# A change to a kernel

A Trainium2 kernel in raw Bass. Each change is traced through the code before it is run; then its result is given, and at the end why.

## The inputs

From the reference program:

~~~python
kernel_name = 'mk_xattn_seq_d2_seqx_r4_8bc5f0'
~~~

The reference program's inputs, by name, type and shape:

~~~text
x: float32 [16, 112, 256]
ctx_768: float32 [16, 375, 192]
L0_xattn_ln1_g: float32 [4, 256]
L0_xattn_ln1_b: float32 [4, 256]
L0_xattn_w_qkv: float32 [4, 256, 3072]
L0_xattn_w_sa_o: float32 [4, 1024, 256]
L0_xattn_b_sa_o: float32 [4, 256]
L0_xattn_ln2_g: float32 [4, 256]
L0_xattn_ln2_b: float32 [4, 256]
L0_xattn_w_q: float32 [4, 256, 1024]
L0_xattn_w_kv: float32 [4, 192, 2048]
L0_xattn_w_ca_o: float32 [4, 1024, 256]
L0_xattn_b_ca_o: float32 [4, 256]
L0_xattn_ln3_g: float32 [4, 256]
L0_xattn_ln3_b: float32 [4, 256]
L0_xattn_w_ff1: float32 [4, 256, 1024]
L0_xattn_b_ff1: float32 [4, 1024]
L0_xattn_w_ff2: float32 [4, 1024, 256]
L0_xattn_b_ff2: float32 [4, 256]
L1_xattn_W_proj: float32 [192, 256]
L1_xattn_b_proj: float32 [256]
L1_xattn_g_state: float32 [256]
L1_xattn_beta_state: float32 [256]
L1_xattn_g_input: float32 [256]
L1_xattn_beta_input: float32 [256]
L1_xattn_g_out: float32 [256]
L1_xattn_beta_out: float32 [256]
L1_xattn_W_u: float32 [512, 256]
L1_xattn_b_u: float32 [256]
L1_xattn_W_r: float32 [512, 256]
L1_xattn_b_r: float32 [256]
L1_xattn_W_n: float32 [512, 256]
L1_xattn_b_n: float32 [256]
~~~

## The kernel

This version passes the check below. Parts that the changes do not touch are left out, as marked.

~~~python
import concourse.bass as bass
from concourse import mybir
from contextlib import ExitStack
INPUTS = ['x', 'ctx_768',
          'L0_xattn_ln1_g', 'L0_xattn_ln1_b', 'L0_xattn_w_qkv', 'L0_xattn_w_sa_o', 'L0_xattn_b_sa_o',
          'L0_xattn_ln2_g', 'L0_xattn_ln2_b', 'L0_xattn_w_q', 'L0_xattn_w_kv', 'L0_xattn_w_ca_o', 'L0_xattn_b_ca_o',
          'L0_xattn_ln3_g', 'L0_xattn_ln3_b', 'L0_xattn_w_ff1', 'L0_xattn_b_ff1', 'L0_xattn_w_ff2', 'L0_xattn_b_ff2',
          'L1_xattn_W_proj', 'L1_xattn_b_proj', 'L1_xattn_g_state', 'L1_xattn_beta_state',
          'L1_xattn_g_input', 'L1_xattn_beta_input', 'L1_xattn_g_out', 'L1_xattn_beta_out',
          'L1_xattn_W_u', 'L1_xattn_b_u', 'L1_xattn_W_r', 'L1_xattn_b_r', 'L1_xattn_W_n', 'L1_xattn_b_n']
def xattn_stack_kernel(nc, x, ctx_768, ln1_g, ln1_b, w_qkv, w_sa_o, b_sa_o, ln2_g, ln2_b, w_q, w_kv, w_ca_o, b_ca_o,
                       ln3_g, ln3_b, w_ff1, b_ff1, w_ff2, b_ff2, W_proj, b_proj, g_state, beta_state,
                       g_input, beta_input, g_out, beta_out, W_u, b_u, W_r, b_r, W_n, b_n, out):
    f32 = mybir.dt.float32
    f32r = mybir.dt.float32r
    ALU = mybir.AluOpType
    ACT = mybir.ActivationFunctionType
    AX = mybir.AxisListType
    ds = bass.ds
    B, T, D = x.shape
    S, C = ctx_768.shape[1:]
    L = w_qkv.shape[0]
    INNER = w_q.shape[2]
    DH = 64
    H = INNER // DH
    HP = H // 2
    SP = S + S % 2
    KT = 3
    KC = S // KT
    CL = C - 128
    PAIRS = B // 2
    T2 = 2 * T
    BLK = 1024
    SLOTS = 4
    ROUNDS = B // 4
    SCALE = DH ** -0.5
    SCALE_OUT = float(D) ** -0.5
    EPS = 1e-5
    PHASES = 3
    SA_J, CA_J, FF_J, L1_J = 18, 38, 4, 12
    ctx = ExitStack()
    with ctx:
        def sb(name, shape, dt=f32):
            return ctx.enter_context(nc.sbuf_tensor(name, shape, dt))
        def sem(name):
            return ctx.enter_context(nc.semaphore(name))
        X = sb("X", [T, B, D])
        WH = sb("WH", [128, 8 * BLK], f32r)
        WL = sb("WL", [128, 8 * BLK], f32r)
# ... lines 50 to 60 left out
        qT = sb("qT", [128, HP, T2])
        kz = sb("kz", [128, HP, 2, T2])
        V = sb("V", [128, 2, KT * INNER])
        qhh = sb("qhh", [128, 2, 2, T], f32r)
        qzl = sb("qzl", [128, 2, 2, T], f32r)
        KS = sb("KS", [128, 2, 2, SP], f32r)
        CT = sb("CT", [128, 2, 3, SP], f32r)
        P = sb("P", [T, 2, 4 * T])
        PT = sb("PT", [128, 2, 4 * T])
# ... lines 70 to 74 left out
        nb = sb("nb", [T, 2, 4])
        O = sb("O", [128, 2, 8 * DH])
# ... lines 77 to 81 left out
        OB = sb("OB", [T, L * PHASES, D])
        hcols = sb("hcols", [128, 4])
        LNV = 2 * L + 2
        FF_V = 6 * LNV
# ... lines 86 to 105 left out
        GO = O[0:T, 0, :].rearrange("p (v d) -> p v d", v=2)
        BP = O[0:KC, 1, 0:D]
# ... lines 108 to 111 left out
        def bank(name):
            return ctx.enter_context(nc.psum_tensor(name, [128, 512], f32))
        PJ = [bank(f"proj{i}") for i in range(2)]
        SC = [bank(f"scores{i}") for i in range(2)]
        TR = [bank(f"probsT{i}") for i in range(2)]
        OA = [bank(f"attn{i}") for i in range(2)]
        ctx_banks = [(SC[0], TR[0]), (SC[1], TR[1]), (OA[0], PJ[0]), (OA[1], PJ[1])]
        ctxT = nc.dram_tensor("ctxT_scratch", (B, 128, 3 * SP), f32).ap()
# ... lines 120 to 138 left out
        def group(prefix, names, pairs=()):
            return {**{n: sem(f"{prefix}_{n}") for n in names},
                    **{n: [sem(f"{prefix}_{n}{i}") for i in range(2)] for n in pairs}}
        sa = group("sa", ["qk_ready", "v_ready", "s_ready", "nb_ready", "exp_done", "t_ready", "o_ready",
                          "ot_ready", "ot_high", "y_ready", "dve_step"], ["pj_done", "pt_done", "o_done", "y_done"])
        ca = group("ca", ["q_ready", "v_ready", "k_high", "s_ready", "nb_ready", "exp_done", "t_ready", "o_ready",
                          "ot_ready", "ot_high", "y_ready", "dve_step", "qz_done"],
                   ["pj_done", "pt_done", "o_done", "y_done", "k_ready"])
# ... lines 147 to 152 left out
        PRIME = 1
# ... lines 154 to 158 left out
            def __init__(self, eng, s, base, per):
                self.eng, self.s, self.base, self.per, self.n = eng, s, base, per, 0
            def __call__(self, ins, before_aggr=False):
                self.n += 1
                ins.then_inc(self.s, 1)
                self.eng.wait_ge(self.s, self.base + self.n)
                if before_aggr:
                    nc.vector.tensor_copy(spare[:, :], mhalf[0:T, 0:1])
            def close(self):
                assert self.n == self.per, (self.n, self.per)
        def rows_of(w, k, c0, n):
            return lambda lay, h: w[ds(lay, 1), k * 128 + 64 * h:k * 128 + 64 * h + 64, c0:c0 + n].rearrange(
                "l p n -> (l p) n")
        def tiles_of(w, k0, n=4):
            return lambda lay, h: w[ds(lay, 1), k0 * 128:(k0 + n) * 128, :].rearrange(
                "l (k p) n -> p (l k) n", p=128)[64 * h:64 * h + 64]
        def last_rows_of(w, c0, n):
            return lambda lay, h: w[ds(lay, 1), 128:128 + CL, c0:c0 + n].rearrange("l p n -> (l p) n")
        SA_BLOCKS = [(2, rows_of(w_qkv, 0, INNER, BLK)), (4, rows_of(w_qkv, 0, 2 * INNER, BLK)),
# ... lines 178 to 180 left out
        CA_BLOCKS = [(0, rows_of(w_q, 0, 0, BLK)), (1, rows_of(w_q, 1, 0, BLK)),
# ... lines 182 to 184 left out
        FF_BLOCKS = [(0, rows_of(w_ff1, 0, 0, BLK)), (1, rows_of(w_ff1, 1, 0, BLK)),
# ... lines 186 to 190 left out
        PER_LAYER = len(SA_BLOCKS) + len(CA_BLOCKS) + len(FF_BLOCKS)
        SHARED = {"sa": (2, 3, 4, 5), "ca": (14, 15), "ff": (16, 17, 18, 19)}
        LAYER_BLOCKS = SA_BLOCKS + CA_BLOCKS + FF_BLOCKS
# ... lines 194 to 208 left out
        def loads(n, lay):
            return 32 * (lay * (PER_LAYER // SLOTS) + n // SLOTS + 1)
        def split_until(n, lay):
            return PRIME + lay * (PER_LAYER // SLOTS) + n // SLOTS + 1
        def highs(n, lay):
            return 2 * (lay * PER_LAYER + n + 1)
        def wcol(blk, off, n):
            return slice(blk * BLK + off, blk * BLK + off + n)
# ... lines 217 to 219 left out
            def load_block(n, cols_n, src, done_before):
                sp.wait_ge(w_split[n % SLOTS], done_before)
                for h in (1, 0):
                    dst = stage[64 * h:64 * h + 64, n % SLOTS, 0:cols_n]
                    a = src(h)
                    if len(a.shape) == 3:
                        dst = dst.rearrange("p (k n) -> p k n", k=a.shape[1])
                    sp.dma_start(dst, a).then_inc(stage_in[n % SLOTS], 16)
# ... lines 228 to 245 left out
            def load_ctx(pair, b):
                sp.dma_start(CT[:, b, :, :].rearrange("p a s -> p (a s)").bitcast(f32),
                             ctxT[ds(2 * pair + b, 1), :, :].rearrange("o p n -> p (o n)")).then_inc(ctx_in[b], 16)
# ... lines 249 to 276 left out
        def _(pool):
# ... lines 278 to 289 left out
            def split_block(n, blk, cols_n, loaded, high, before):
                pool.wait_ge(stage_in[n % SLOTS], loaded)
                pool.wait_ge(w_split[(n - 1) % SLOTS], before)
                half = min(cols_n, BLK // 2)
                for c in range(0, cols_n, half):
                    nc.gpsimd.tensor_tensor(WH[:, wcol(blk, c, half)], stage[:, n % SLOTS, c:c + half],
                                            zeros[:, 0:half], ALU.add).then_inc(w_high, 1)
                pool.wait_ge(w_high, high)
                nc.gpsimd.tensor_tensor(WL[:, wcol(blk, 0, cols_n)], stage[:, n % SLOTS, 0:cols_n],
                                        WH[:, wcol(blk, 0, cols_n)].bitcast(f32), ALU.subtract) \
                    .then_inc(w_split[n % SLOTS], 1)
            def layer_blocks(blocks, lay, powers):
                pool.wait_ge(ln_rstd, powers)
                for n in blocks:
                    for s, v in last_use(n, lay):
                        pool.wait_ge(s, PRIME + v)
                    split_block(n, LAYER_BLOCKS[n][0], BLK, loads(n, lay), highs(n, lay),
                                split_until(n - 1, lay))
            def power(event, src, dst, ready, done, per=1):
                pool.wait_ge(ready, event)
                nc.gpsimd.tensor_tensor(dst, src, mhalf[0:T, 0:2], ALU.pow).then_inc(done, 1)
            power(1, vare[:, :], rstd[:, :], ln_var, ln_rstd)
            with pool.Fori(0, L) as lay:
# ... lines 313 to 318 left out
                with pool.Fori(0, PAIRS) as pair:
                    pool.wait_ge(w_split[13 % SLOTS], split_until(13, lay))
                    it = lay * PAIRS + pair
                    pool.wait_ge(ca["qz_done"], PRIME + it * (12 * HP))
                    pool.wait_ge(ln_rstd, lay * (PHASES * PAIRS) + PAIRS + pair + 1)
                    power(lay * (PHASES * PAIRS) + PAIRS + pair + 2, vare[:, :], rstd[:, :], ln_var, ln_rstd)
                    pool.wait_ge(ln_rstd, lay * (PHASES * PAIRS) + PAIRS + pair + 2)
                    for hp in range(2 * HP):
# ... lines 327 to 330 left out
                        if hp >= 2:
                            pool.wait_ge(ca["s_ready"], it * (2 * H) + 2 * hp - 2)
                        pool.wait_ge(ca["qz_done"], PRIME + it * (12 * HP) + 6 * hp)
                        for to in (0, 1):
                            for a in range(2):
                                r0 = 64 * (a ^ to)
                                nc.gpsimd.tensor_tensor(qhh[r0:r0 + 64, hp % 2, a, :],
                                                        qT[64 * a:64 * a + 64, h2, b * T:(b + 1) * T],
                                                        zeros[64 * a:64 * a + 64, 0:T], ALU.add).then_inc(ca["qz_done"], 1)
                        pool.wait_ge(ca["qz_done"], PRIME + it * (12 * HP) + 6 * hp + 4)
                        for a in range(2):
                            src = qT[64 * a:64 * a + 64, h2, b * T:(b + 1) * T]
                            nc.gpsimd.tensor_tensor(qzl[64 * a:64 * a + 64, hp % 2, a, :], src,
                                                    qhh[64 * a:64 * a + 64, hp % 2, a, :].bitcast(f32),
                                                    ALU.subtract).then_inc(ca["qz_done"], 1)
                with pool.Fori(0, PAIRS) as pair:
                    pool.wait_ge(ca["qz_done"], PRIME + (lay + 1) * (PAIRS * 12 * HP))
                    pool.wait_ge(ln_rstd, lay * (PHASES * PAIRS) + 2 * PAIRS + pair + 1)
                    power(lay * (PHASES * PAIRS) + 2 * PAIRS + pair + 2, vare[:, :], rstd[:, :], ln_var, ln_rstd)
# ... lines 350 to 367 left out
        def _(pe):
            def three(o, sh, sl, mh, ml, start, stop):
                nc.tensor.matmul(o, sh, mh, start=start, stop=False)
                nc.tensor.matmul(o, sh, ml, start=False, stop=False)
                return nc.tensor.matmul(o, sl, mh, start=False, stop=stop)
            def turn(o, src, n):
                return nc.tensor.transpose(o, src, ident[0:n, 0:n])
            def ln_turn(banks, event, pj=None, j=0):
                for b in range(2):
                    if pj:
                        pj(j + b)
                    pe.wait_ge(ln_xn, event * 2 + b + 1)
                    turn(banks[b][:, 0:T], xn[:, b, 0:128], T)
                    turn(banks[b][:, T:T2], xn[:, b, 128:256], T).then_inc(ln_turned, 1)
            def wait_block(n, lay):
                pe.wait_ge(w_split[n % SLOTS], split_until(n, lay))
# ... lines 384 to 400 left out
            with pe.Fori(0, L) as lay:
                git0 = lay * (PHASES * PAIRS)
                with pe.Fori(0, PAIRS) as pair:
# ... lines 404 to 412 left out
                    def pj(j):
                        pe.wait_ge(sa["pj_done"][j % 2], PRIME + pb + j // 2)
                        return PJ[j % 2]
                    def pj_out(j):
                        pe.wait_ge(sa["pj_done"][j % 2], PRIME + pb + j // 2 + 1)
# ... lines 418 to 426 left out
                    def scores(s):
                        b = s // 4
                        for c in range(2):
                            hp = 2 * (s % 4) + c
                            last = nc.tensor.matmul(SC[s % 2][0:T, c * T2:(c + 1) * T2], qT[:, hp, b * T:(b + 1) * T],
                                                    kz[:, hp, :, b * T:(b + 1) * T], start=True, stop=True)
                        last.then_inc(sa["s_ready"], 1)
# ... lines 434 to 447 left out
                    def turn_out(i, j):
                        o = pj(j)
                        pe.wait_ge(sa["o_done"][i % 2], PRIME + it * 2 + i // 2 + 1)
                        for c in range(4):
                            last = turn(o[:, c * T:(c + 1) * T], O[0:T, i % 2, c * 128:(c + 1) * 128], T)
                        last.then_inc(sa["ot_ready"], 1)
                    def project(b, cs):
                        for c in cs:
                            w = wcol(6, c * D, D)
                            last = three(SC[b][0:T, 0:D], OTh[:, 8 * b + c, :], OTl[:, 8 * b + c, :], WH[:, w], WL[:, w],
                                         c == 0, c == HP - 1)
                        return last
# ... lines 460 to 497 left out
                    turn_out(3, 17)
                    project(0, range(4, HP)).then_inc(sa["y_ready"], 1)
                    pj_out(16)
                    project(1, range(0, 4))
                    pj_out(17)
                    project(1, range(4, HP)).then_inc(sa["y_ready"], 1)
                with pe.Fori(0, PAIRS) as pair:
                    for i in range(2):
# ... lines 506 to 513 left out
                    def pj(j):
                        pe.wait_ge(ca["pj_done"][j % 2], PRIME + pb + j // 2)
                        return PJ[j % 2]
                    def pj_out(j):
                        pe.wait_ge(ca["pj_done"][j % 2], PRIME + pb + j // 2 + 1)
# ... lines 519 to 527 left out
                    def values(b, n):
                        t, c = n // 2, n % 2
                        tt = slice(t * KC, (t + 1) * KC)
                        o = pj(CA_JOBS[("v", b, n)])
                        w, wl = wcol(3, c * 512, 512), wcol(5, c * 512, 512)
                        three(o[0:KC, :], CT[:, b, 0, tt], CT[:, b, 1, tt], WH[:, w], WL[:, w], True, False)
                        nc.tensor.matmul(o[0:KC, :], CT[:, b, 2, tt], WH[:, wl], start=False, stop=False)
                        nc.tensor.matmul(o[0:KC, :], CT[:, b, 2, tt], WL[:, wl], start=False, stop=True) \
                            .then_inc(ca["v_ready"], 1)
                    def keys(hp):
                        b, h2 = hp // HP, hp % HP
                        o = pj(CA_JOBS[("k", hp)])
                        w, wl = wcol(2, h2 * 128, 128), wcol(4, h2 * 128, 128)
                        three(o[:, 0:SP], WH[:, w], WL[:, w], CT[:, b, 0, :], CT[:, b, 1, :], True, False)
                        nc.tensor.matmul(o[:, 0:SP], WH[:, wl], CT[:, b, 2, :], start=False, stop=False)
                        nc.tensor.matmul(o[:, 0:SP], WL[:, wl], CT[:, b, 2, :], start=False, stop=True) \
                            .then_inc(ca["k_ready"][b], 1)
                    def turn_out(i):
                        o = pj(CA_JOBS[("ot", i)])
                        pe.wait_ge(ca["o_done"][i % 2], PRIME + it * 2 + i // 2 + 1)
                        for c in range(4):
                            last = turn(o[:, c * T:(c + 1) * T], O[0:T, i % 2, c * 128:(c + 1) * 128], T)
                        last.then_inc(ca["ot_ready"], 1)
# ... lines 551 to 563 left out
                    def scores(h):
                        hp, a = h // 2, h % 2
                        if h < 2:
                            pe.wait_ge(ca["exp_done"], PRIME + it * (2 * H))
                            pe.wait_ge(ca["y_done"][h], PRIME + it)
                        if a == 0:
                            pe.wait_ge(ca["qz_done"], PRIME + it * (12 * HP) + 6 * hp + 6)
                            pj_out(CA_JOBS[("k", hp)])
                        nc.tensor.matmul(SC[h % 2][0:T, 0:SP], qhh[:, hp % 2, a, :], KS[:, hp % 2, a, :], start=True, stop=False)
                        nc.tensor.matmul(SC[h % 2][0:T, 0:SP], qzl[:, hp % 2, a, :], KS[:, hp % 2, a, :], start=False, stop=True) \
                            .then_inc(ca["s_ready"], 1)
                    def turn_probs(h):
                        pe.wait_ge(ca["exp_done"], PRIME + it * (2 * H) + h + 1)
                        pe.wait_ge(ca["pt_done"][h % 2], PRIME + it * H + h // 2)
                        for t in range(KT):
                            last = turn(TR[h % 2][0:KC, t * T:(t + 1) * T], P[:, h % 2, t * KC:(t + 1) * KC], T)
                        last.then_inc(ca["t_ready"], 1)
# ... lines 581 to 628 left out
                    def pj(j):
                        pe.wait_ge(ff["pj_done"][j % 2], PRIME + pb + j // 2)
                        return PJ[j % 2]
# ... lines 632 to 659 left out
            with pe.Fori(0, PAIRS) as pair:
                pb = pair * (L1_J // 2)
                def pj(j):
                    pe.wait_ge(l1["pj_done"][j % 2], PRIME + pb + j // 2)
                    return PJ[j % 2]
                def pj_out(j):
                    pe.wait_ge(l1["pj_done"][j % 2], PRIME + pb + j // 2 + 1)
# ... lines 667 to 682 left out
                def tokens(b):
                    for n, ts in enumerate(((0, 1), (2,))):
                        o = pj(5 + 2 * b + n)
                        for c, t in enumerate(ts):
                            tt = slice(t * KC, (t + 1) * KC)
                            oc = o[0:KC, c * D:(c + 1) * D]
                            w, wl = wcol(7, 0, D), wcol(0, 0, D)
                            three(oc, CT[:, b, 0, tt], CT[:, b, 1, tt], WH[:, w], WL[:, w], True, False)
                            nc.tensor.matmul(oc, CT[:, b, 2, tt], WH[:, wl], start=False, stop=False)
                            last = nc.tensor.matmul(oc, CT[:, b, 2, tt], WL[:, wl], start=False, stop=True)
                        last.then_inc(l1["tok_ready"], 1)
# ... lines 694 to 718 left out
                o_u = pj(10)
                def gate_half(o, blk, m, h, l, rows):
                    for k in range(2):
                        w = wcol(blk, (rows + k) * D + m * 128, 128)
                        last = three(o[:, m * T2:(m + 1) * T2], WH[:, w], WL[:, w], h[:, k, :], l[:, k, :],
                                     rows == 0 and k == 0, rows == 2 and k == 1)
                    return last
# ... lines 726 to 755 left out
        def _(act):
            def copy(o, i):
                return nc.scalar.activation(o, i, ACT.Copy)
            def affine_done(pj_done, base, j):
                for n in (j, j + 1):
                    act.wait_ge(pj_done[n % 2], PRIME + base + n // 2 + 1)
            def batch(i, u):
                return i * (-4) + (B - 4 + u)
            def load_raw(i, u):
                act.dma_start(craw[u], ctx_768[ds(batch(i, u), 1), :, :].rearrange("o (t p) c -> p (o t) c", p=KC)) \
                    .then_inc(ctx_raw_in[u], 16)
            def ctx_round(i, more):
                for u in range(4):
                    act.wait_ge(ctx_turned, 4 * i + u + 1)
                    act.wait_ge(ctx_stored[u], PRIME + 16 * i)
                    copy(ctx_slots[u][:, 0, 0:S], ctx_banks[u][0][:, 0:S])
                    copy(ctx_slots[u][0:CL, 2, 0:S], ctx_banks[u][1][0:CL, 0:S]).then_inc(ctx_high, 1)
                    if more:
                        load_raw(i + 1, u)
                for u in range(4):
                    act.wait_ge(ctx_split[u], PRIME + i + 1)
                    act.dma_start(ctxT[ds(batch(i, u), 1), :, :].rearrange("o p n -> p (o n)"),
                                  ctx_slots[u].rearrange("p a s -> p (a s)").bitcast(f32)).then_inc(ctx_stored[u], 16)
            for u in range(4):
                load_raw(0, u)
            act.wait_ge(first_affine, 2)
            copy(hTh[:, :, :], hTf[:, :, :]).then_inc(ln_high, 1)
            act.wait_ge(consts_set, 8)
            with act.Fori(0, ROUNDS - 1) as i:
                ctx_round(i, True)
            ctx_round(ROUNDS - 1, False)
            def split_high(blocks, lay):
                for n in blocks:
                    for s, v in last_use(n, lay):
                        act.wait_ge(s, PRIME + v)
                    act.wait_ge(stage_in[n % SLOTS], loads(n, lay))
                    act.wait_ge(w_high, highs(n - 1, lay))
                    copy(WH[:, wcol(LAYER_BLOCKS[n][0], 0, BLK)], stage[:, n % SLOTS, :]).then_inc(w_high, 2)
            with act.Fori(0, L) as lay:
                nc.scalar.activation(warm[:, :], mhalf[:, 0:1], ACT.Exp)
                split_high(SHARED["sa"], lay)
                with act.Fori(0, PAIRS) as pair:
                    it = lay * PAIRS + pair
                    pb = it * (SA_J // 2)
                    for hp in range(HP):
                        act.wait_ge(sa["qk_ready"], it * 8 + hp + 1)
                        o = PJ[hp % 2]
                        copy(qT[:, hp, :], o[:, 0:T2])
                        copy(kz[0:64, hp, 0, :], o[0:64, T2:2 * T2])
                        copy(kz[64:128, hp, 1, :], o[64:128, T2:2 * T2]).then_inc(sa["pj_done"][hp % 2], 1)
                    def out_high(i, j):
                        act.wait_ge(sa["ot_ready"], it * 4 + i + 1)
                        for u in (2, 3):
                            act.wait_ge(ctx_stored[u], PRIME + 16 * ROUNDS)
                        copy(OTh[:, 4 * i:4 * i + 4, :].rearrange("p c t -> p (c t)"), PJ[j % 2][:, 0:4 * T]) \
                            .then_inc(sa["ot_high"], 1)
                    for s in range(11):
                        if s < 8:
                            act.wait_ge(sa["nb_ready"], it * 8 + s + 1)
                            for c in range(4):
                                h = 4 * (s % 4) + c
                                last = nc.scalar.activation(P[:, s % 2, c * T:(c + 1) * T], SC[s % 2][0:T, c * T:(c + 1) * T],
                                                            ACT.Exp, bias=nb[:, s % 2, c:c + 1], scale=SCALE,
                                                            accum_out=rs[:, s // 4, h:h + 1])
                            last.then_inc(sa["exp_done"], 1)
                        if s == 3:
                            affine_done(sa["pj_done"], pb, 12)
                            copy(hTh[:, :, :], hTf[:, :, :]).then_inc(ln_high, 1)
                        if s == 5:
                            out_high(0, 14)
                        if s == 7:
                            out_high(1, 15)
                        if s == 9:
                            out_high(2, 16)
                        if s == 10:
                            out_high(3, 17)
                split_high(SHARED["ca"], lay)
                with act.Fori(0, PAIRS) as pair:
                    it = lay * PAIRS + pair
                    for q in range(4):
                        act.wait_ge(ca["q_ready"], PRIME + it * 4 + q + 1)
                        copy(qT[:, 2 * q:2 * q + 2, :].rearrange("p a t -> p (a t)"), PJ[q % 2][:, 0:2 * T2]) \
                            .then_inc(ca["pj_done"][q % 2], 1)
                    for job in CA_ORDER:
                        if job[0] == "k":
                            hp = job[1]
                            b = hp // HP
                            act.wait_ge(ca["k_ready"][b], PRIME + it * HP + hp % HP + 1)
                            for a in range(2):
                                rows = slice(64 * a, 64 * a + 64)
                                last = copy(KS[rows, hp % 2, a, :], PJ[CA_JOBS[job] % 2][rows, 0:SP])
                            last.then_inc(ca["k_high"], 1)
                        elif job[0] == "ln":
                            affine_done(ca["pj_done"], it * (CA_J // 2), CA_JOBS[job])
                            copy(hTh[:, :, :], hTf[:, :, :]).then_inc(ln_high, 1)
                        elif job[0] == "ot":
                            i = job[1]
                            act.wait_ge(ca["ot_ready"], it * 4 + i + 1)
                            copy(OTh[:, 4 * i:4 * i + 4, :].rearrange("p c t -> p (c t)"),
                                 PJ[CA_JOBS[job] % 2][:, 0:4 * T]).then_inc(ca["ot_high"], 1)
                        elif job[0] == "s":
                            h = job[1]
                            act.wait_ge(ca["nb_ready"], it * (2 * H) + h + 1)
                            nc.scalar.activation(P[:, h % 2, 0:S], SC[h % 2][0:T, 0:S], ACT.Exp,
                                                 bias=nb[:, h % 2, 0:1], scale=SCALE,
                                                 accum_out=rs[:, h // H, h % H:h % H + 1]).then_inc(ca["exp_done"], 1)
                        elif job[0] == "t":
                            h = job[1]
                            act.wait_ge(ca["t_ready"], it * (2 * H) + h + 1)
                            copy(PT[0:KC, h % 2, 0:KT * T], TR[h % 2][0:KC, 0:KT * T]).then_inc(ca["pt_done"][h % 2], 1)
                nc.scalar.activation(warm[:, :], mhalf[:, 0:1], ACT.Gelu)
                split_high(SHARED["ff"], lay)
                with act.Fori(0, PAIRS) as pair:
                    it = lay * PAIRS + pair
# ... lines 870 to 876 left out
                    act.wait_ge(ff["ln_done"], 2 * (it + 1))
                    copy(hTh[:, :, :], hTf[:, :, :]).then_inc(ln_high, 1)
            nc.scalar.activation(warm[:, :], mhalf[:, 0:1], ACT.Exp)
            with act.Fori(0, PAIRS) as pair:
                pb = pair * (L1_J // 2)
                act.wait_ge(ff["dve_step"], L * PAIRS * FF_STEPS)
                copy(xs[:, :, :], X[:, ds(2 * pair, 2), :]).then_inc(l1["xs_done"], 1)
                act.wait_ge(l1["x_ready"], pair + 1)
                copy(xT[:, :, :].rearrange("p k t -> p (k t)"), PJ[0][:, 0:2 * T2]).then_inc(l1["pj_done"][0], 1)
                for j in range(1, 5):
                    b, m = (j - 1) // 2, (j - 1) % 2
# ... lines 888 to 890 left out
                for b in range(2):
                    act.wait_ge(l1["nb_ready"], pair * 2 + b + 1)
                    nc.scalar.activation(P[:, b, 0:S], SC[b][0:T, 0:S], ACT.Exp, bias=nb[:, b, 0:1], scale=SCALE_OUT,
                                         accum_out=rs[:, b, 0:1]).then_inc(l1["exp_done"], 1)
                for b in range(2):
                    act.wait_ge(l1["t_ready"], pair * 2 + b + 1)
                    copy(PT[0:KC, b, 0:KT * T], TR[b][0:KC, 0:KT * T]).then_inc(l1["pt_done"][b], 1)
                act.wait_ge(l1["in_done"], 2 * (pair + 1))
                copy(inTh, inT).then_inc(l1["in_high"], 1)
                for n, (dst, j, c0) in enumerate(((rT, 9, 2), (uT, 10, 0))):
                    act.wait_ge(l1["g_ready"], pair * 3 + n + 1)
# ... lines 902 to 905 left out
                act.wait_ge(l1["ln_done"], 2 * (pair + 1))
                copy(hTh[:, :, :], hTf[:, :, :]).then_inc(ln_high, 1)
                act.wait_ge(l1["g_ready"], pair * 3 + 3)
                for m in range(2):
# ... lines 910 to 913 left out
        def _(dve):
            def ln_stats(step, nxt):
                for b in range(2):
                    last = nc.vector.bn_stats(bst[:, b, :], X[:, ds(2 * nxt + b, 1), :].rearrange("p o d -> p (o d)"))
                step(last, before_aggr=True)
                for b in range(2):
                    last = nc.vector.bn_aggr(mv[:, b, :], bst[:, b, :])
                step(last)
                nc.vector.tensor_scalar(vare[:, :], mv[:, :, 1], EPS, None, ALU.add).then_inc(ln_var, 1)
            def ln_norm(nxt, var_value):
                dve.wait_ge(ln_rstd, var_value)
                for b in range(2):
                    nc.vector.tensor_scalar(xn[:, b, :], X[:, ds(2 * nxt + b, 1), :].rearrange("p o d -> p (o d)"),
                                            mv[:, b, 0:1], rstd[:, b:b + 1], ALU.subtract, ALU.mult).then_inc(ln_xn, 1)
            def ln_affine_to(gcol, banks, done, event):
                for b in range(2):
                    dve.wait_ge(ln_turned, event * 2 + b + 1)
                    for k in range(2):
                        ins = nc.vector.tensor_scalar(hTf[:, k, b * T:(b + 1) * T], banks[b][:, k * T:(k + 1) * T],
                                                      pcol[:, ds(gcol + k, 1)], pcol[:, ds(gcol + LNV + k, 1)],
                                                      ALU.mult, ALU.add)
                    ins.then_inc(done[b], 1)
            def split_low(blocks, lay):
                for n in blocks:
                    c = wcol(LAYER_BLOCKS[n][0], 0, BLK)
                    dve.wait_ge(w_high, highs(n, lay))
                    nc.vector.tensor_tensor(WL[:, c], stage[:, n % SLOTS, :], WH[:, c].bitcast(f32), ALU.subtract) \
                        .then_inc(w_split[n % SLOTS], 1)
            def ln_low_part(event):
                dve.wait_ge(ln_high, event + 1)
                nc.vector.tensor_tensor(hTl[:, :, :], hTf[:, :, :], hTh[:, :, :].bitcast(f32), ALU.subtract) \
                    .then_inc(ln_low, 1)
            def negmax(step, h, src, n, scale):
                step(nc.vector.reduce_max(mx[:, h % 2, 0:n], src, AX.X))
                return nc.vector.tensor_scalar(nb[:, h % 2, 0:n], mx[:, h % 2, 0:n], -scale, None, ALU.mult)
            def normalise(step, i, s, base_step, done):
                step(nc.vector.reciprocal(rinv[:, i % 2, :], rs[:, i // 2, 8 * (i % 2):8 * (i % 2) + 8]))
                nc.vector.tensor_tensor(O[0:T, i % 2, :].rearrange("p (h d) -> p h d", h=8),
                                        OA[i % 2][0:T, :].rearrange("p (h d) -> p h d", h=8),
                                        rinv[:, i % 2, :].unsqueeze(2).broadcast_to([T, 8, DH]),
                                        ALU.mult).then_inc(done, 1)
            def out_low(i, bk, s, pj_done):
                nc.vector.tensor_tensor(OTl[:, 4 * i:4 * i + 4, :].rearrange("p c t -> p (c t)"),
                                        PJ[bk][:, 0:4 * T],
                                        OTh[:, 4 * i:4 * i + 4, :].rearrange("p c t -> p (c t)").bitcast(f32),
                                        ALU.subtract).then_inc(pj_done[bk], 1)
            def residual(step, bt, y, slot, read, added):
                xb = X[:, ds(bt, 1), :].rearrange("p o d -> p (o d)")
                nc.vector.tensor_tensor(xb, y[0:T, 0:D], xb, ALU.add).then_inc(read, 1)
                dve.wait_ge(read, PRIME + added)
                step(nc.vector.tensor_tensor(xb, xb, OB[:, ds(slot, 1), :].rearrange("p o d -> p (o d)"), ALU.add))
# ... lines 965 to 976 left out
            with dve.Fori(0, ROUNDS) as i:
                for u, c in enumerate(ctx_slots):
                    dve.wait_ge(ctx_high, 4 * i + u + 1)
                    nc.vector.tensor_tensor(c[:, 1, 0:S], ctx_banks[u][0][:, 0:S], c[:, 0, 0:S].bitcast(f32), ALU.subtract)
                    nc.vector.tensor_tensor(c[CL:2 * CL, 2, 0:S], ctx_banks[u][1][0:CL, 0:S],
                                            c[0:CL, 2, 0:S].bitcast(f32), ALU.subtract).then_inc(ctx_split[u], 1)
            with dve.Fori(0, L) as lay:
                split_low(SHARED["sa"], lay)
                with dve.Fori(0, PAIRS) as pair:
                    it = lay * PAIRS + pair
                    event = lay * (PHASES * PAIRS) + pair + 1
                    nxt = (pair + 1) % PAIRS
                    gcol = 2 * lay + (pair + 1) // PAIRS * (2 * LNV)
                    step = Steps(dve, sa["dve_step"], it * SA_STEPS, SA_STEPS)
                    def sa_negmax(s):
                        dve.wait_ge(sa["s_ready"], it * 8 + s + 1)
                        negmax(step, s, SC[s % 2][0:T, 0:4 * T].rearrange("p (c t) -> p c t", c=4), 4, SCALE) \
                            .then_inc(sa["nb_ready"], 1)
                    ln_stats(step, nxt)
                    ln_norm(nxt, event + 1)
                    for s in range(2):
                        sa_negmax(s)
                    for n in range(4):
                        j = 8 + n
                        dve.wait_ge(sa["v_ready"], PRIME + it * 4 + n + 1)
                        nc.vector.tensor_copy(V[0:T, n // 2, (n % 2) * 512:(n % 2) * 512 + 512], PJ[j % 2][0:T, :]) \
# ... lines 1003 to 1030 left out
                with dve.Fori(0, PAIRS) as pair:
# ... lines 1032 to 1036 left out
                    ln_stats(step, nxt)
                    ln_norm(nxt, event + 1)
                    for job in CA_ORDER:
                        bk = CA_JOBS.get(job, 0) % 2
                        if job[0] == "v":
                            b, n = job[1], job[2]
                            dve.wait_ge(ca["v_ready"], PRIME + it * 12 + 6 * b + n + 1)
                            vc = (n // 2) * INNER + (n % 2) * 512
                            nc.vector.tensor_copy(V[0:KC, b, vc:vc + 512], PJ[bk][0:KC, :]).then_inc(ca["pj_done"][bk], 1)
                        elif job[0] == "k":
                            hp = job[1]
                            dve.wait_ge(ca["k_high"], it * (2 * HP) + hp + 1)
                            for a in range(2):
                                rows, other = slice(64 * a, 64 * a + 64), slice(64 - 64 * a, 128 - 64 * a)
                                last = nc.vector.tensor_tensor(KS[other, hp % 2, a, :], PJ[bk][rows, 0:SP],
                                                               KS[rows, hp % 2, a, :].bitcast(f32), ALU.subtract)
                            last.then_inc(ca["pj_done"][bk], 1)
                        elif job[0] == "s":
                            h = job[1]
                            dve.wait_ge(ca["s_ready"], it * (2 * H) + h + 1)
                            negmax(step, h, SC[h % 2][0:T, 0:S], 1, SCALE).then_inc(ca["nb_ready"], 1)
                        elif job[0] == "ln":
                            b0 = CA_JOBS[job] % 2
                            ln_affine_to(gcol, (PJ[b0], PJ[1 - b0]), (ca["pj_done"][b0], ca["pj_done"][1 - b0]), event)
                        elif job[0] == "lnlow":
                            ln_low_part(event)
                        elif job[0] == "pv" and job[1] % 8 == 7:
                            i = job[1] // 8
                            dve.wait_ge(ca["o_ready"], it * 4 + i + 1)
                            normalise(step, i, 0, 0, ca["o_done"][i % 2])
# ... lines 1067 to 1074 left out
                with dve.Fori(0, PAIRS) as pair:
# ... lines 1076 to 1081 left out
                    for q in range(4):
                        dve.wait_ge(ff["pj_done"][q % 2], PRIME + it * (FF_J // 2) + q // 2 + 1)
                        step(nc.vector.tensor_copy(Gh[:, 2 * q:2 * q + 2, :], Gf[:, 2 * q:2 * q + 2, :]))
                        nc.vector.tensor_tensor(Gl[:, 2 * q:2 * q + 2, :], Gf[:, 2 * q:2 * q + 2, :],
                                                Gh[:, 2 * q:2 * q + 2, :].bitcast(f32), ALU.subtract).then_inc(ff["g_split"], 1)
                        if q == 0:
                            ln_norm(nxt, event + 1)
# ... lines 1089 to 1094 left out
            with dve.Fori(0, PAIRS) as pair:
# ... lines 1096 to 1098 left out
                for b in range(2):
# ... lines 1100 to 1105 left out
                    if b == 0:
                        for h in range(2):
                            dve.wait_ge(l1["s_ready"], pair * 2 + h + 1)
                            negmax(step, h, SC[h][0:T, 0:S], 1, SCALE_OUT).then_inc(l1["nb_ready"], 1)
                ln_stats(step, (pair + 1) % PAIRS)
                ln_norm((pair + 1) % PAIRS, event + 1)
# ... lines 1112 to 1119 left out
                for b in range(2):
                    nc.vector.tensor_scalar(routed[:, b, :], routed[:, b, :], mv[:, b, 0:1], rstd[:, b:b + 1],
                                            ALU.subtract, ALU.mult).then_inc(l1["norm"], 1)
                for b in range(2):
                    dve.wait_ge(l1["in_ready"], pair * 2 + b + 1)
# ... lines 1125 to 1128 left out
                dve.wait_ge(l1["in_high"], pair + 1)
                nc.vector.tensor_tensor(inTl, inT, inTh.bitcast(f32), ALU.subtract).then_inc(l1["in_low"], 1)
                pb = pair * (L1_J // 2)
                dve.wait_ge(l1["pj_done"][1], PRIME + pb + 9 // 2 + 1)
                step(nc.vector.tensor_scalar(rT, rT, 0.5, 0.5, ALU.mult, ALU.add))
                step(nc.vector.tensor_tensor(rp, rT, hTf[:, :, :], ALU.mult))
                step(nc.vector.tensor_copy(rph, rp))
                nc.vector.tensor_tensor(rpl, rp, rph.bitcast(f32), ALU.subtract).then_inc(l1["rp_split"], 1)
                dve.wait_ge(l1["pj_done"][0], PRIME + pb + 10 // 2 + 1)
                step(nc.vector.tensor_scalar(uT, uT, 0.5, 0.5, ALU.mult, ALU.add))
# ... lines 1139 to 1151 left out
                dve.wait_ge(l1["rstd"], pair * 2 + 2)
                for b in range(2):
                    step(nc.vector.tensor_scalar(yn[:, b, :], yn[:, b, :], mv[:, b, 0:1], rstd[:, b:b + 1],
                                                 ALU.subtract, ALU.mult))
                    step(nc.vector.tensor_tensor(yn[:, b, :], yn[:, b, :], GO[:, 0, :], ALU.mult))
                    dve.wait_ge(l1["y_stored"], PRIME + pair * 32)
                    nc.vector.tensor_tensor(y[:, b, :], yn[:, b, :], GO[:, 1, :], ALU.add).then_inc(l1["y_done"], 1)
                step.close()
def _ca_order():
    order = [("k", 0), ("v", 0, 0), ("v", 0, 1), ("k", 1), ("s", 0), ("s", 1)] + [("v", 0, n) for n in range(2, 6)]
    for s in range(2, 35):
        if s % 2 == 0 and s // 2 + 1 < 16:
            order.append(("k", s // 2 + 1))
        if s - 2 < 32:
            order.append(("t", s - 2))
        if s < 32:
            order.append(("s", s))
        if 0 <= s - 3:
            order.append(("pv", s - 3))
        if 4 <= s < 10:
            order.append(("v", 1, s - 4))
        order += {12: [("ot", 0)], 13: [("otlow", 0)], 20: [("ot", 1)], 21: [("otlow", 1)], 22: [("ln",)],
                  24: [("lnlow",)], 28: [("ot", 2)], 29: [("otlow", 2)], 32: [("y", 0, (0, 1))]}.get(s, [])
    return order + [("y", 0, (2, 3)), ("ot", 3), ("otlow", 3), ("y", 0, (4, 5, 6, 7)), ("y", 1, (0, 1, 2, 3)),
                    ("y", 1, (4, 5, 6, 7))]
def _ca_jobs(order):
    at, n = {}, 4
    for job in order:
        if job[0] in ("v", "k", "ot"):
            at[job] = n
            n += 1
        if job[0] == "ln":
            at[job] = n
            n += 2
    assert n == 38, n
    return at
CA_ORDER = _ca_order()
CA_JOBS = _ca_jobs(CA_ORDER)
SA_STEPS, CA_STEPS_DVE, FF_STEPS, L1_STEPS = 16, 40, 8, 26
PARAM_DMAS = 1 + 6 + 2 + 1 + 6 + 3
def kernel(**inputs):
    import numpy as np
    import concourse.bacc as bacc
    from concourse.bass_utils import run_bass_kernel_spmd
    nc = bacc.Bacc("TRN2", target_bir_lowering=False, num_devices=1)
    arrays, args = {}, []
    for name in INPUTS:
        a = np.ascontiguousarray(inputs[name])
        arrays[name] = a
        args.append(nc.dram_tensor(name, a.shape, mybir.dt.from_np(a.dtype), kind="ExternalInput").ap())
    shape = inputs['x'].shape
    args.append(nc.dram_tensor("out", shape, mybir.dt.float32, kind="ExternalOutput").ap())
    xattn_stack_kernel(nc, *args)
    r = run_bass_kernel_spmd(nc, [arrays], core_ids=[0])
    return r.results[0]["out"]
~~~

## The check

Each version is built for the chip and then run in the instruction-level simulator with its race detector on. The run must end, and the outputs must be finite and agree with the reference within bounds. A version can fail by a data race, a semaphore race, a deadlock, NaN or inf, wrong values, a read of memory that it has not written, or a refusal by the build. The simulator fills memory that was never written with NaN and refuses most reads of bytes that still belong to an earlier tile.

## Change 1, to the kernel above

~~~diff
--- before.py
+++ after.py
@@ -800,7 +800,7 @@
                     for hp in range(HP):
                         act.wait_ge(sa["qk_ready"], it * 8 + hp + 1)
                         o = PJ[hp % 2]
-                        copy(qT[:, hp, :], o[:, 0:T2])
+                        nc.scalar.activation(qT[:, hp, :], o[:, 0:T2], ACT.Copy, scale=-SCALE)
                         copy(kz[0:64, hp, 0, :], o[0:64, T2:2 * T2])
                         copy(kz[64:128, hp, 1, :], o[64:128, T2:2 * T2]).then_inc(sa["pj_done"][hp % 2], 1)
                     def out_high(i, j):
@@ -815,7 +815,7 @@
                             for c in range(4):
                                 h = 4 * (s % 4) + c
                                 last = nc.scalar.activation(P[:, s % 2, c * T:(c + 1) * T], SC[s % 2][0:T, c * T:(c + 1) * T],
-                                                            ACT.Exp, bias=nb[:, s % 2, c:c + 1], scale=SCALE,
+                                                            ACT.Exp, bias=nb[:, s % 2, c:c + 1], scale=-1.0,
                                                             accum_out=rs[:, s // 4, h:h + 1])
                             last.then_inc(sa["exp_done"], 1)
                         if s == 3:
@@ -834,17 +834,16 @@
                     it = lay * PAIRS + pair
                     for q in range(4):
                         act.wait_ge(ca["q_ready"], PRIME + it * 4 + q + 1)
-                        copy(qT[:, 2 * q:2 * q + 2, :].rearrange("p a t -> p (a t)"), PJ[q % 2][:, 0:2 * T2]) \
+                        nc.scalar.activation(qT[:, 2 * q:2 * q + 2, :].rearrange("p a t -> p (a t)"),
+                                             PJ[q % 2][:, 0:2 * T2], ACT.Copy, scale=-SCALE) \
                             .then_inc(ca["pj_done"][q % 2], 1)
                     for job in CA_ORDER:
-                        if job[0] == "k":
-                            hp = job[1]
+                        if job[0] == "k_high":
+                            hp, a = job[1:]
                             b = hp // HP
                             act.wait_ge(ca["k_ready"][b], PRIME + it * HP + hp % HP + 1)
-                            for a in range(2):
-                                rows = slice(64 * a, 64 * a + 64)
-                                last = copy(KS[rows, hp % 2, a, :], PJ[CA_JOBS[job] % 2][rows, 0:SP])
-                            last.then_inc(ca["k_high"], 1)
+                            copy(KS[64 * a:64 * a + 64, hp % 2, a, :], PJ[CA_JOBS[("k", hp)] % 2][64 * a:64 * a + 64, 0:SP]) \
+                                .then_inc(ca["k_high"], 1)
                         elif job[0] == "ln":
                             affine_done(ca["pj_done"], it * (CA_J // 2), CA_JOBS[job])
                             copy(hTh[:, :, :], hTf[:, :, :]).then_inc(ln_high, 1)
@@ -857,7 +856,7 @@
                             h = job[1]
                             act.wait_ge(ca["nb_ready"], it * (2 * H) + h + 1)
                             nc.scalar.activation(P[:, h % 2, 0:S], SC[h % 2][0:T, 0:S], ACT.Exp,
-                                                 bias=nb[:, h % 2, 0:1], scale=SCALE,
+                                                 bias=nb[:, h % 2, 0:1], scale=-1.0,
                                                  accum_out=rs[:, h // H, h % H:h % H + 1]).then_inc(ca["exp_done"], 1)
                         elif job[0] == "t":
                             h = job[1]
@@ -943,6 +942,8 @@
                 dve.wait_ge(ln_high, event + 1)
                 nc.vector.tensor_tensor(hTl[:, :, :], hTf[:, :, :], hTh[:, :, :].bitcast(f32), ALU.subtract) \
                     .then_inc(ln_low, 1)
+            def least(h, src, n):
+                return nc.vector.tensor_reduce(nb[:, h % 2, 0:n], src, AX.X, ALU.min)
             def negmax(step, h, src, n, scale):
                 step(nc.vector.reduce_max(mx[:, h % 2, 0:n], src, AX.X))
                 return nc.vector.tensor_scalar(nb[:, h % 2, 0:n], mx[:, h % 2, 0:n], -scale, None, ALU.mult)
@@ -990,7 +991,7 @@
                     step = Steps(dve, sa["dve_step"], it * SA_STEPS, SA_STEPS)
                     def sa_negmax(s):
                         dve.wait_ge(sa["s_ready"], it * 8 + s + 1)
-                        negmax(step, s, SC[s % 2][0:T, 0:4 * T].rearrange("p (c t) -> p c t", c=4), 4, SCALE) \
+                        least(s, SC[s % 2][0:T, 0:4 * T].rearrange("p (c t) -> p c t", c=4), 4) \
                             .then_inc(sa["nb_ready"], 1)
                     ln_stats(step, nxt)
                     ln_norm(nxt, event + 1)
@@ -1043,18 +1044,19 @@
                             dve.wait_ge(ca["v_ready"], PRIME + it * 12 + 6 * b + n + 1)
                             vc = (n // 2) * INNER + (n % 2) * 512
                             nc.vector.tensor_copy(V[0:KC, b, vc:vc + 512], PJ[bk][0:KC, :]).then_inc(ca["pj_done"][bk], 1)
-                        elif job[0] == "k":
-                            hp = job[1]
-                            dve.wait_ge(ca["k_high"], it * (2 * HP) + hp + 1)
-                            for a in range(2):
-                                rows, other = slice(64 * a, 64 * a + 64), slice(64 - 64 * a, 128 - 64 * a)
-                                last = nc.vector.tensor_tensor(KS[other, hp % 2, a, :], PJ[bk][rows, 0:SP],
-                                                               KS[rows, hp % 2, a, :].bitcast(f32), ALU.subtract)
-                            last.then_inc(ca["pj_done"][bk], 1)
+                        elif job[0] == "k_low":
+                            hp, a = job[1:]
+                            bk = CA_JOBS[("k", hp)] % 2
+                            dve.wait_ge(ca["k_high"], it * (4 * HP) + 2 * hp + a + 1)
+                            rows, other = slice(64 * a, 64 * a + 64), slice(64 - 64 * a, 128 - 64 * a)
+                            last = nc.vector.tensor_tensor(KS[other, hp % 2, a, :], PJ[bk][rows, 0:SP],
+                                                           KS[rows, hp % 2, a, :].bitcast(f32), ALU.subtract)
+                            if a == 1:
+                                last.then_inc(ca["pj_done"][bk], 1)
                         elif job[0] == "s":
                             h = job[1]
                             dve.wait_ge(ca["s_ready"], it * (2 * H) + h + 1)
-                            negmax(step, h, SC[h % 2][0:T, 0:S], 1, SCALE).then_inc(ca["nb_ready"], 1)
+                            least(h, SC[h % 2][0:T, 0:S], 1).then_inc(ca["nb_ready"], 1)
                         elif job[0] == "ln":
                             b0 = CA_JOBS[job] % 2
                             ln_affine_to(gcol, (PJ[b0], PJ[1 - b0]), (ca["pj_done"][b0], ca["pj_done"][1 - b0]), event)
@@ -1158,14 +1160,20 @@
                     nc.vector.tensor_tensor(y[:, b, :], yn[:, b, :], GO[:, 1, :], ALU.add).then_inc(l1["y_done"], 1)
                 step.close()
 def _ca_order():
-    order = [("k", 0), ("v", 0, 0), ("v", 0, 1), ("k", 1), ("s", 0), ("s", 1)] + [("v", 0, n) for n in range(2, 6)]
+    def parts(hp, a):
+        return [("k_high", hp, a)], [("k_low", hp, a)]
+    whole = lambda hp: [("k", hp), ("k_high", hp, 0), ("k_high", hp, 1), ("k_low", hp, 0), ("k_low", hp, 1)]
+    order = whole(0) + [("v", 0, 0), ("v", 0, 1)] + whole(1) + [("s", 0), ("s", 1)] + [("v", 0, n) for n in range(2, 6)]
     for s in range(2, 35):
         if s % 2 == 0 and s // 2 + 1 < 16:
             order.append(("k", s // 2 + 1))
+        high, low = parts(s // 2 + 1, s % 2) if s // 2 + 1 < 16 else ([], [])
         if s - 2 < 32:
             order.append(("t", s - 2))
+        order += high
         if s < 32:
             order.append(("s", s))
+        order += low
         if 0 <= s - 3:
             order.append(("pv", s - 3))
         if 4 <= s < 10:
@@ -1187,7 +1195,7 @@
     return at
 CA_ORDER = _ca_order()
 CA_JOBS = _ca_jobs(CA_ORDER)
-SA_STEPS, CA_STEPS_DVE, FF_STEPS, L1_STEPS = 16, 40, 8, 26
+SA_STEPS, CA_STEPS_DVE, FF_STEPS, L1_STEPS = 8, 8, 8, 26
 PARAM_DMAS = 1 + 6 + 2 + 1 + 6 + 3
 def kernel(**inputs):
     import numpy as np
~~~

### Trace

1. Hunks in diff order.
 - SA q copy: `qT[:, hp, :]` from `PJ[hp % 2]`, now Copy with `scale=-SCALE`.
 - SA exp: `scale=-1.0`, bias `nb`, source `SC[s % 2]`.
 - CA q copy: `qT` from `PJ[q % 2]`, scaled by `-SCALE`.
 - ACT job `"k"` becomes `("k_high", hp, a)`: one half of `KS`, one `k_high` increment per half.
 - CA exp: `scale=-1.0`.
 - New `least`: min-reduce from `SC` directly into `nb`.
 - SA and CA callers use `least` instead of `negmax`.
 - DVE job `"k"` becomes `("k_low", hp, a)`: waits on `k_high` and releases `pj_done` only for a = 1.
 - `_ca_order`: `whole(0)`, `whole(1)`, then the halves spread over steps s and s+1.
 - `SA_STEPS` 16 to 8, `CA_STEPS_DVE` 40 to 8.

2. The sign algebra. Scores now hold z = -SCALE·q·k. `least` gives min z = -max(SCALE·q·k). The exponent is -1.0·z + nb = SCALE·q·k - max, the same value as before. The Trainium skill's ScalarE page gives `func(scale * in + bias)`, which covers both the scaled Copy and the Exp. SA scores use `qT` as the matmul operand. CA splits `qT` into `qhh` and `qzl`, and both carry the sign. The values agree.

3. Step counts. SA had eight `negmax` calls with one `step` each, so 16 - 8 = 8. CA had 32, so 40 - 32 = 8. Both constants match, and L1 keeps `negmax` and its 26.

4. Does dropping the `step` leave `nb[:, h % 2]` open to overwrite while exp h-2 still reads it? In CA, `least(h)` waits `s_ready` for h. PE reaches `scores(h)` after job `("t", h-2)` in the order, and `turn_probs(h-2)` waits `exp_done` for h-1 increments, so exp h-2 has finished. For h < 2, `scores` waits `exp_done` at `it * (2 * H)`. In SA the matching PE lines are partly left out; `scores(s)` uses the same `SC` slot that exp s-2 read, but its guard is not printed. `mx` is no longer touched here, so there is no hazard inside `least`.

5. The `k_high` counts. Each hp gives two increments, 2·16 = 32 per pair with HP = 8, and 4·HP = 32. The wait for (hp, a) is `it*32 + 2*hp + a + 1`: (0,0) gives 1, (7,1) gives 16, (15,1) gives 32. ACT emits them in hp, a order. The counts are consistent.

6. `KS` reuse. `k_high(2, 0)` rewrites slot 0, which `scores(0)` and `scores(1)` read. It waits `k_ready` from `keys(2)`, which comes after `scores(1)` in the order. The skill's TensorE page says MATMULs complete in program order, so those reads have ended. For (2, 1) the same increment serves. `k_low(hp, 0)` writes rows 64:128 of entry a = 0, and `k_high(hp, 1)` writes rows 64:128 of entry a = 1, so they do not overlap.

7. ACT and DVE on one `PJ` bank: `k_low(hp, 0)` reads rows 0:64 while `k_high(hp, 1)` reads rows 64:128. The PSUM page says different 32-partition quadrants of one bank may be accessed together. That closes it.

8. Release of `PJ` now comes later: k of step s (even) was drained at its own place; now its last read is `k_low(hp, 1)` at step s+1. Job numbers from `_ca_jobs`: k0 = 4, v = 5, 6, k1 = 7, v = 8..11, k2 = 12 (s=2), k3 = 13, v = 14 (s=4), v = 15 (s=5), k4 = 16, v = 17 (s=6), v = 18 (s=7), k5 = 19, v = 20 (s=8), v = 21 (s=9), k6 = 22 (s=10), k7 = 23, ot0 = 24 (s=12), k8 = 25, k9 = 26, k10 = 27, k11 = 28, ot1 = 29 (s=20), k12 = 30, ln = 31 and 32 (s=22), k13 = 33, k14 = 34, k15 = 35, ot2 = 36, ot3 = 37. The total reaches 38.

9. Does any job need a bank whose key is still waiting for its second half? At s=5, v = 15 needs bank 1 free from k3 = 13. `k_low(3, 1)` stands in step 5 right after `("s", 5)`, and v stands after `pv`, so it is released first. At s=7, v = 18 needs k4 = 16, released at s=7 before v. At s=9, v = 21 needs k5 = 19, likewise. At s=12, ot0 = 24 needs k6 = 22, released at s=11. At s=20, ot1 = 29 needs k10 = 27, released at s=19. At s=28, ot2 = 36 needs k14 = 34, released at s=27. These hold.

10. The remaining case is s=22. The order there is `("k", 12)`, `t 20`, `k_high(12, 0)`, `s 22`, `k_low(12, 0)`, `pv 19`, then `("ln",)`. `k_high(12, 1)` and `k_low(12, 1)` belong to s=23, after `ln`. The `ln` job holds numbers 31 and 32, and 32 is bank 0, the bank of k12 = 30. `ln_turn` runs `pj(j + b)`, so for b = 1 it waits `pj_done[0] >= PRIME + pb + 16`. The sixteen even jobs 0..30 must be released, job 30 included. Only `k_low(12, 1)` with `if a == 1` releases job 30.

11. Can DVE reach `k_low(12, 1)`? At its own `ln` job, `ln_affine_to` first does `dve.wait_ge(ln_turned, event * 2 + b + 1)` for b = 0, then b = 1. The b = 1 increment comes from the PE transpose stuck behind `pj(32)`. DVE therefore stops before step 23. ACT at `ln` does `affine_done`, waiting `pj_done` for jobs 31 and 32, so it stops before `k_high(12, 1)` as well. PE waits for DVE, DVE waits for PE, and ACT waits for both.

12. Could another increment satisfy PE? Bank 0 increments come in order from the q copies, v, k_low, out_low and ln. By then the count is 15 of the needed 16. `ln_affine_to` would give bank 0 its next one only after `ln_turned` for b = 1. None is left. The exact PE call for job `ln` is in left-out lines; `ln_turn` takes `pj` and `j` for this purpose, and job pairs 31 and 32 are numbered for it. Were `pj` not passed, the transposes would overwrite bank 0 with no wait behind the reads of `k_high(12, 0)` and `k_low(12, 0)`, a race instead.

13. Weighing. The signs, counts, `nb` in CA and the bank halves hold. The circular wait at s=22 of the first pair's cross-attention occurs on every schedule, since PE, ACT and DVE follow the same order list. The forecast is a hang; the lesser alternative is a race on `PJ[0]`, should the unseen call omit `pj`.

Verdict before the run: it deadlocks (chance of passing: 4 in 100).

### Result

The version deadlocked.

~~~text
DeadlockException: Deadlock detected!
simulate(): machine quiescent with 11 timeline(s) still parked — deadlock:
  Core 0: PE waits for ACT, ACT waits for DVE, DVE waits for PE.
  The program has branches, so an instruction said to be still to come may never run.
  Core 0: PE is stuck at I-2172 (RegisterAlu, just before kernel.py:374): ca_pj_done0 (Sem167) is 16 and must be >= 17. ACT I-3232 (Activation, kernel.py:837) adds 1 on each pass of its loop, and ACT is stuck in that loop at I-3463; 18 more instructions would add to it.
  Core 0: ACT is stuck at I-3463 (Activation, kernel.py:758): ca_pj_done0 (Sem167) is 16 and must be >= 18. DVE I-4143 (TensorTensor, kernel.py:1052) adds 1 on each pass of its loop, and DVE is stuck in that loop at I-4398; 18 more instructions would add to it.
  Core 0: DVE is stuck at I-4398 (TensorScalarPtr, kernel.py:931): ln_turned (Sem131) is 19 and must be >= 20. PE I-1257 (Matmult, kernel.py:374) adds 1 on eac
~~~

## Why change 1 failed

Another version passed the same check. Against the failing version:

~~~diff
--- before.py
+++ after.py
@@ -1178,8 +1178,8 @@
             order.append(("pv", s - 3))
         if 4 <= s < 10:
             order.append(("v", 1, s - 4))
-        order += {12: [("ot", 0)], 13: [("otlow", 0)], 20: [("ot", 1)], 21: [("otlow", 1)], 22: [("ln",)],
-                  24: [("lnlow",)], 28: [("ot", 2)], 29: [("otlow", 2)], 32: [("y", 0, (0, 1))]}.get(s, [])
+        order += {12: [("ot", 0)], 13: [("otlow", 0)], 20: [("ot", 1)], 21: [("otlow", 1)], 31: [("ln",)],
+                  33: [("lnlow",)], 28: [("ot", 2)], 29: [("otlow", 2)], 32: [("y", 0, (0, 1))]}.get(s, [])
     return order + [("y", 0, (2, 3)), ("ot", 3), ("otlow", 3), ("y", 0, (4, 5, 6, 7)), ("y", 1, (0, 1, 2, 3)),
                     ("y", 1, (4, 5, 6, 7))]
 def _ca_jobs(order):
~~~

In `_ca_order`, step s = 22 appends `("k", 12)`, `("k_high", 12, 0)`, `("k_low", 12, 0)` and then `("ln",)`. The second half of key 12 comes at s = 23. `_ca_jobs` numbers key 12 as 30 and `ln` as 31 and 32, so 30 and 32 share `PJ[0]`.

On the first pair, `pj(32)` waits for `PRIME + pb + 32 // 2` = 1 + 0 + 16 = 17. The prime and the fifteen releases of jobs 0 to 28 give 16, as the message prints. The seventeenth belongs to `k_low(12, 1)`, because of `if a == 1`.

DVE is at `ln_affine_to`, holding `ln_turned` 19 against 20. ACT is in `affine_done`, 16 against 1 + 16 + 1 = 18, so `k_high(12, 1)` is never issued either. The message names ACT's q copy as an adder; that is a later pass of its loop, and the missing increment is DVE's.

In the original kernel one job `("k", 12)` drained both halves before `ln`.

Moving `ln` to s = 31 makes it jobs 35 and 36, after key 15 (33) is drained at s = 29 and `otlow` 2 has freed 34. That is a cure; `lnlow` follows at 33. The rule, every release ahead of the wait that needs it, comes from the code. A chip would hang too, by the skill page on hangs (unsatisfiable semaphore waits); not run.

The trace in hindsight. The forecast was right. Step 10 decided it: `pj(32)` against the release of job 30 left for s = 23; it rests on the job numbers 4 to 37 listed in step 8, and its PRIME + 16 matches the printed 17. One slip, in step 11: "ACT waits for both". Both increments ACT lacks on `pj_done[0]`, for jobs 30 and 32, are DVE's, and the message says "ACT waits for DVE". Step 12 leaned on the left-out `ln_turn` call; the stall at 17 settles that `pj` is passed, so its alternative of a race falls away. Step 4 left the guard of SA `nb` open; the passing version keeps that change and the simulator did not object. Step 13's "first pair" holds, since 17 requires `pb` = 0.

To carry over. When a bank's release is split and its last half moves to a later place in an order list that several engines share, renumber the jobs and check that no job between the halves needs that same bank, above all a job that takes two numbers.
